# A change to a kernel

A Trainium2 kernel in raw Bass. Each change is traced through the code before it is run; then its result is given, and at the end why.

## The inputs

From the reference program:

~~~python
kernel_name = 'mk_decoder_preln_d1_seqx_r4_e3e38f'
~~~

The reference program's inputs, by name, type and shape:

~~~text
x: float32 [8, 112, 512]
ctx_2048: float32 [8, 375, 512]
L0_attn_Wq: float32 [512, 512]
L0_attn_Wkv: float32 [512, 256]
L0_attn_Wo: float32 [512, 512]
L0_attn_bo: float32 [512]
L0_xattn_q_w: float32 [512, 512]
L0_xattn_q_b: float32 [512]
L0_xattn_k_w: float32 [512, 512]
L0_xattn_k_b: float32 [512]
L0_xattn_v_w: float32 [512, 512]
L0_xattn_v_b: float32 [512]
L0_xattn_k_img_w: float32 [512, 512]
L0_xattn_k_img_b: float32 [512]
L0_xattn_v_img_w: float32 [512, 512]
L0_xattn_v_img_b: float32 [512]
L0_xattn_o_w: float32 [512, 512]
L0_xattn_o_b: float32 [512]
L0_xattn_norm_q_w: float32 [512]
L0_xattn_norm_k_w: float32 [512]
L0_xattn_norm_k_img_w: float32 [512]
L0_ffn_Wg: float32 [8, 512, 512]
L0_ffn_Wu: float32 [8, 512, 512]
L0_ffn_Wd: float32 [8, 512, 512]
L0_ffn_Wr: float32 [512, 8]
L0_ffn_temperature: float32 [1]
~~~

## The kernel

This version passes the check below. Parts that the changes do not touch are left out, as marked.

~~~python
from contextlib import ExitStack
import numpy as np
import concourse.bass as bass
from concourse import mybir
F32 = mybir.dt.float32
F32R = mybir.dt.float32r
ALU = mybir.AluOpType
ACT = mybir.ActivationFunctionType
AX = mybir.AxisListType
P = 128
B, S, D = 8, 112, 512
C = D // P
NH, HD = 16, 32
G = 4
R = NH // G
# ... lines 16 to 18 left out
KEYS = IMGP + TXT
TILE = [P, P, KEYS - 2 * P]
CKEYS = 3 * P
# ... lines 22 to 27 left out
NTOK = B * S
# ... lines 29 to 38 left out
def due(value):
    return not isinstance(value, int) or value > 0
# ... lines 41 to 47 left out
        self.start, self.per = self.base + self.n, per
# ... lines 49 to 52 left out
def decoder(nc, x, ctxT, ctx_txt, ctx_last, wkv, wo_attn, bo8, wkT, wkiT, wvT, wviT, wqT, woT, ob, cols,
            wg, wu, wd, wr, out):
    with ExitStack() as ctx:
        base = 16640
        end = 229368
        def at(name, offset, shape, dt=F32):
            size = int(np.prod(shape[1:])) * 4
            assert base + offset + size <= end and offset % 32 == 0, (name, offset, size)
            return nc.alloc_sbuf_tensor_at(name, list(shape), dt, offset=base + offset)
# ... lines 62 to 75 left out
        rm = at("rm", 1920, [S, B])
        meanT = at("meanT", 1952, [P, C, B])
        vT = at("vT", 2080, [P, B])
        vrep = at("vrep", 2112, [P, G, B])
        mcorr = at("mcorr", 2240, [P, B])
        vlast = at("vlast", 2496, [B, D])
        tril = at("tril", 5120, [P, E, E])
        KT0, VV0, QF0 = 5376, 5376 + 48128, 5376 + 48128 + 49152
        KT = at("KT", KT0, [P, C, B, KEYS])
        VV = at("VV", VV0, [P, B, 3, D])
        wk_hi, wk_lo = pair("wk", VV0, [P, C, D])
        txt_raw = [at(f"txt_raw{t}", VV0 + 16384 + 7552 * t, [P, C, TXTN]) for t in range(2)]
        txt_hi, txt_lo = pair("txt", VV0 + 31488, [P, C, TXTN])
        A0 = QF0
        wki_hi, wki_lo = pair("wki", A0, [P, C, D])
        wv_hi, wv_lo = pair("wv", A0 + 16384, [P, C, D])
        wvi_hi, wvi_lo = pair("wvi", A0 + 32768, [P, C, D])
        woA = at("woA", A0 + 32768, [P, G, D])
        wvA = at("wvA", A0 + 40960, [P, C, P])
        rep = at("rep", A0 + 43008, [P, G, R, HD])
        o8 = at("o8", A0 + 45056, [B, D])
        CT0 = A0 + 49152
# ... lines 98 to 103 stand in the diff
        sel = at("sel", CT0 + 16384, [B, B, S])
        QF = at("QF", QF0, [P, C, NTOK])
        X1 = QF0 + 14336
        xt1_hi, xt1_lo = pair("xt1", X1, [P, C, NTOK])
# ... lines 108 to 115 stand in the diff
        nmax, psums, prec = (at(n, 4544 + 128 * i, [S, G, R, 2]) for i, n in enumerate(("nmax", "psums", "prec")))
        nmr = at("nmr", 4928, [S, B])
        wo_raw = at("wo_raw", QF0 + 28672, [P, C, D])
        prob = [at(f"prob{i}", QF0 + 36864 + 6016 * i, [S, R, KEYS]) for i in range(4)]
        wo_hi, wo_lo = pair("wo", QF0 + 60928, [P, C, D])
        ks_hi, ks_lo = zip(*(pair(f"ks{i}", X1 + 66560 + 3008 * i, [P, KEYS]) for i in range(2)))
        vs_hi, vs_lo = zip(*(pair(f"vs{i}", X1 + 72576 + 3072 * i, [P, 3, P]) for i in range(2)))
        xn2 = [at(f"xn2_{i}", KT0 + 43008 + 2048 * i, [S, D]) for i in range(2)]
        X0 = (end - base - 16384) // 32 * 32
        X = at("X", X0, [S, B, D])
        ot_hi, ot_lo = zip(*(pair(f"ot{i}", VV0 + 16384 + 3584 * i, [P, C, S]) for i in range(4)))
        r0 = QF0 + 77312
        zT = at("zT", X1, [E, NTOK])
        wr_hi, wr_lo = pair("wr", r0, [P, C, WRP])
        rank2 = at("rank2", r0 + 2304, [P, NT, E, E])
        z, inh, dist, zone, fb, rnk = (at(n, r0 + 4096 + 224 * i, [P, NT, E])
                                       for i, n in enumerate(("z", "inh", "dist", "zone", "fb", "rnk")))
        s1, s2 = (at(n, r0 + 5440 + 32 * i, [P, NT]) for i, n in enumerate(("s1", "s2")))
        xt_hi, xt_lo = pair("xt", KT0, [P, C, NTOK])
        acc = at("acc", KT0 + 28672, [P, NT, D])
        silu = [at(f"silu{i}", KT0 + 43008 + 2048 * i, [P, 4 * P]) for i in range(2)]
        wtok = at("wtok", KT0 + 47104, [P, NT, E])
        h_hi, h_lo = pair("h", QF0, [P, FC, NTOK])
        e_raw = [at(f"e_raw{i}", QF0 + 28672 + 8192 * i, [P, C, D]) for i in range(3)]
        eu, ed, eg = ([pair(f"{n}{i}", (VV0, QF0 + 53248)[i] + 16384 * k, [P, C, D]) for i in range(2)]
                      for k, n in enumerate(("eu", "ed", "eg")))
        hf = [at(f"hf{i}", QF0 + 102400 + 2048 * i, [P, 4 * P]) for i in range(2)]
        ps = ctx.enter_context(nc.psum_tensor("ps", [P, 8, 512], F32))
        (d_wk, d_x, d_small, d_attn, d_wq, d_ob, d_wo, d_acc, d_wr, d_out, d_vl) = (
            sem(n) for n in ("d_wk", "d_x", "d_small", "d_attn", "d_wq", "d_ob", "d_wo", "d_acc", "d_wr", "d_out", "d_vl"))
        d_txt = [sem(f"d_txt{t}") for t in range(2)]
        d_w = [sem(f"d_w{i}") for i in range(2)]
        d_ctx = [sem(f"d_ctx{i}") for i in range(2)]
# ... lines 149 to 178 left out
        ctx_hi_done = sem("ctx_hi_done")
        ctx_lo_done = sem("ctx_lo_done")
# ... lines 181 to 186 left out
        k_fin = sem("k_fin")
        vl_mm = sem("vl_mm")
        vl_done = sem("vl_done")
        wq_hi_done = sem("wq_hi_done")
        wq_lo_done = sem("wq_lo_done")
# ... lines 192 to 197 left out
        q_sum = sem("q_sum")
        qss_mm = sem("qss_mm")
        qx_done = sem("qx_done")
        qr_done = sem("qr_done")
        q_fin = sem("q_fin")
        ob_done = sem("ob_done")
        qs_zero = sem("qs_zero")
        sk_qhi = sem("sk_qhi")
        sk_hi = sem("sk_hi")
        sk_klo = sem("sk_klo")
        sk_qlo = sem("sk_qlo")
        s_mm = sem("s_mm")
# ... lines 210 to 252 left out
        ds = bass.ds
        def row(t, b):
            return t[:, ds(b, 1), :].rearrange("p a n -> p (a n)")
        def mm3(pe, o, wh, wl, xh, xl, first, last):
            pe.matmul(o, wh, xh, start=first, stop=False)
            pe.matmul(o, wh, xl, start=False, stop=False)
            return pe.matmul(o, wl, xh, start=False, stop=last)
# ... lines 260 to 265 left out
        n_acc = 1 + sum(1 for i in range(1, NTOK) if i % S == 0 or i % P == 0)
        block = ctx.enter_context(nc.Block())
        @block.sync
        def _(sp):
            sp.dma_start(wk_raw[:], wkT).then_inc(d_wk, 16)
            sp.dma_start(txt_raw[0][:], ctx_txt[0]).then_inc(d_txt[0], 16)
            sp.dma_start(X[:], x.rearrange("b q d -> q b d")).then_inc(d_x, 16)
            sp.dma_start(col[:], cols).then_inc(d_small, 16)
            sp.dma_start(wr_raw[:], wr.rearrange("(c p) e -> p c e", p=P)).then_inc(d_wr, 16)
            sp.dma_start(txt_raw[1][:], ctx_txt[1]).then_inc(d_txt[1], 16)
            sp.dma_start(wvA[:], wkv.rearrange("(c p) n -> p c n", p=P)[:, :, P:2 * P]).then_inc(d_attn, 16)
            sp.dma_start(woA[:], wo_attn.rearrange("(g p) n -> p g n", p=P)).then_inc(d_attn, 16)
            sp.dma_start(o8[:], bo8).then_inc(d_attn, 16)
            sp.dma_start(w_slot[0][:], wkiT).then_inc(d_w[0], 16)
            sp.dma_start(w_slot[1][:], wvT).then_inc(d_w[1], 16)
            sp.wait_ge(w_lo_done, 1)
            sp.dma_start(w_slot[0][:], wviT).then_inc(d_w[0], 16)
            sp.wait_ge(wk_lo_done, 1)
            def load_ctx(b, i, par):
                if due(b - 1):
                    sp.wait_ge(ctx_lo_done, b - 1)
                sp.dma_start(ctx_raw[par][:], ctxT[ds(b, 1)].rearrange("a p c n -> (a p) c n")).then_inc(d_ctx[par], 16)
# ... lines 288 to 298 stand in the diff
            for b in range(B):
                sp.dma_start(VV[0:1, b, 2, :], vlast[b:b + 1, :]).then_inc(d_vl, 16)
            sp.wait_ge(q_mm, 2 * C)
            sp.dma_start(wo_raw[:], woT).then_inc(d_wo, 16)
            sp.wait_ge(wo_lo_done, 1)
            def load_e(e, i, par):
                for k, w in enumerate((wg, wu, wd)):
                    if due(3 * e + k - 2):
                        sp.wait_ge(e_lo_done, 3 * e + k - 2)
                    if isinstance(e, int) and 3 * e + k == 1:
                        sp.wait_ge(t_mm, 3 * B * G)
                    sp.dma_start(e_raw[k][:], w[ds(e, 1)].rearrange("a (c p) n -> p (a c) n", p=P)).then_inc(d_e[k], 16)
            load_e(0, 0, 0)
            flat = 0
            while flat < NTOK:
                b, s = divmod(flat, S)
                t, p = divmod(flat, P)
                n = min(S - s, P - p)
                if s == 0:
                    sp.wait_ge(x2_done, b + 1)
                sp.dma_start(acc[p:p + n, t, :], X[s:s + n, b, :]).then_inc(d_acc, 16)
                flat += n
            load_e(1, 0, 1)
            pairs(sp, 1, E // 2, load_e)
            for j in range(NT):
                if due(NT * (E - 1) + j + 1):
                    sp.wait_ge(acc_done, NT * (E - 1) + j + 1)
                sp.dma_start(out[j * P:(j + 1) * P, :], acc[:, j, :]).then_inc(d_out, 16)
            sp.wait_ge(d_out, 16 * NT)
        @block.tensor
        def _(pe):
            def ktxt(u):
# ... lines 331 to 333 left out
                if due(u - 3):
# ... lines 335 to 368 left out
            for b in range(B):
                if due(b - 3):
                    pe.wait_ge(x1_done, b - 3)
                pe.matmul(ps[0:S, 4 + b % 4, :], sel[:, b, :], o8[:, :], start=True, stop=True).then_inc(a5_mm, 1)
            def sumsq(b):
                pe.wait_ge(k_sum, b + 1)
                if due(b):
                    pe.wait_ge(kx_done, b)
                pe.matmul(ps[:, 7, 0:KEYS], ones[:, :], ksum[:, :], start=True, stop=True).then_inc(ss_mm, 1)
            def values(b, par, t, last=False):
                if due(3 * b + t - 2):
                    pe.wait_ge(v_evac, 3 * b + t - 2)
                wh, wl = (wv_hi, wv_lo) if t == 2 else (wvi_hi, wvi_lo)
                for k in range(C):
                    mm = mm3(pe, ps[:, 4 + t, :], ctx_hi[par][:, k, t * P:(t + 1) * P],
                             ctx_lo[par][:, k, t * P:(t + 1) * P], wh[:, k, :], wl[:, k, :], k == 0, k == C - 1)
                mm.then_inc(vl_mm if last else v_mm, 1)
            def project(b, i, par, first=False):
                pe.wait_ge(ctx_lo_done, b + 1)
                for c in range(C):
                    pe.wait_ge(k_evac, 5 + 4 * b + c)
                    for k in range(C):
                        mm = mm3(pe, ps[:, c, 0:IMGP], wki_hi[:, k, c * P:(c + 1) * P], wki_lo[:, k, c * P:(c + 1) * P],
                                 ctx_hi[par][:, k, 0:IMGP], ctx_lo[par][:, k, 0:IMGP], k == 0, k == C - 1)
# ... lines 393 to 402 left out
            pe.wait_ge(ctx_lo_done, B + 1)
            values(B, 0, 0, True)
            sumsq(B - 1)
            def transpose_x(b, src, bank, done, free, out_sem):
                pe.wait_ge(done, b + 1)
                if due(b - 1):
# ... lines 409 to 414 left out
            def qsumsq(h):
                pe.wait_ge(q_sum, h + 1)
                pe.wait_ge(q_evac, 4 * h + 1)
                pe.matmul(ps[:, 2 + 2 * h, 0:HALF], ones[:, :], qsum[:, :], start=True, stop=True).then_inc(qss_mm, 1)
            for b in range(B // 2):
                transpose_x(b, xn1, b % 2, xn1_done, xt1_lo_done, x1t_mm)
            pe.wait_ge(wq_lo_done, 1)
            for u in range(2 * C):
                h, c = divmod(u, C)
                bank = 2 + 2 * h + c
                pe.wait_ge(xt1_lo_done, B // 2 * (h + 1))
                if u == 2:
                    pe.wait_ge(v_evac, 3 * B)
                    pe.wait_ge(vl_done, 1)
                if bank == 7:
                    pe.wait_ge(kx_done, B)
                if h == 1 and c < 2:
                    pe.wait_ge(q_evac, 3 + c)
                for k in range(C):
                    mm = mm3(pe, ps[:, bank, 0:HALF], wq_hi[:, k, c * P:(c + 1) * P], wq_lo[:, k, c * P:(c + 1) * P],
                             xt1_hi[:, k, h * HALF:(h + 1) * HALF], xt1_lo[:, k, h * HALF:(h + 1) * HALF],
                             k == 0, k == C - 1)
# ... lines 437 to 445 stand in the diff
                pe.wait_ge(sk_qlo, 4 * n + 4)
                if due(8 * (n - 1) + 4 * a + 4):
                    pe.wait_ge(exp_done, 8 * (n - 1) + 4 * a + 4)
                s = g % 2
                for r in (2 * a, 2 * a + 1):
                    rows, o = slice(HD * r, HD * r + HD), ps[0:S, r, 0:KEYS]
                    pe.matmul(o, qs_hi[s][:, r, :], ks_hi[s][:, :], start=True, stop=False)
                    pe.matmul(o, qs_hi[s][:, r, :], ks_lo[s][:, :], start=False, stop=False)
                    mm = pe.matmul(o, qs_lo[s][rows, :], ks_hi[s][rows, :], start=False, stop=True)
                mm.then_inc(s_mm, 1)
            def turn(n, g, t):
                m = 3 * n + t
                pe.wait_ge(norm_done, 4 * n + 4)
                if due(m - 1):
                    pe.wait_ge(pt_lo_done, m - 1)
                k = TILE[t]
                for r in range(R):
                    mm = pe.transpose(ps[0:k, 4 + (g + t) % 2, r * S:(r + 1) * S], prob[g][:, r, t * P:t * P + k],
                                      ident[0:S, 0:S])
                mm.then_inc(t_mm, 1)
            def pv(n, g, t):
# ... lines 467 to 469 left out
                if due(4 * (n - 1)):
                    pe.wait_ge(diag_done, 4 * (n - 1))
                k, v, p, o = TILE[t], g % 2, t, ps[:, 6 + g % 2, 0:R * S]
                mm = mm3(pe, o, vs_hi[v][0:k, t, :], vs_lo[v][0:k, t, :], pt_hi[p][0:k, :], pt_lo[p][0:k, :],
                         t == 0, t == 2)
                mm.then_inc(pv_mm, 1)
            def project_out(b):
                pe.wait_ge(ot_lo_done, b + 1)
                if due(b - 3):
                    pe.wait_ge(x2_done, b - 3)
                for k in range(C):
                    mm = mm3(pe, ps[0:S, b % 4, :], ot_hi[b % 4][:, k, :], ot_lo[b % 4][:, k, :],
                             wo_hi[:, k, :], wo_lo[:, k, :], k == 0, k == C - 1)
                mm.then_inc(o_mm, 1)
            def attend(b, first=False, last=False):
                for g in range(G):
                    n = 4 * b + g
                    for t in range(3):
                        turn(n, g, t)
                        if t < 2 and not (last and g + 2 >= G):
                            scores(n + 2, (g + 2) % G, t)
                        if not (first and 3 * g + t < 2):
                            back = (t - 2) // 3
                            pv(n + back, (g + back) % G, (t - 2) % 3)
            pe.wait_ge(qx_done, 1)
# ... lines 495 to 500 stand in the diff
            with pe.Fori(1, B - 1) as b:
                attend(b)
            attend(B - 1, last=True)
            pe.wait_ge(wo_lo_done, 1)
            pe.wait_ge(exp_done, 8 * B * G)
            project_out(0)
            pv(B * G - 1, G - 1, 1)
            project_out(1)
            pv(B * G - 1, G - 1, 2)
            def logits(h):
                pe.wait_ge(wr_lo_done, 1)
                pe.wait_ge(xt_lo_done, B // 2 * (h + 1))
                pe.wait_ge(diag_done, 4 * B * G)
                for k in range(C):
                    mm = mm3(pe, ps[0:WRP, 6 + h, 0:HALF], wr_hi[:, k, :], wr_lo[:, k, :],
                             xt_hi[:, k, h * HALF:(h + 1) * HALF], xt_lo[:, k, h * HALF:(h + 1) * HALF], k == 0, k == C - 1)
                mm.then_inc(z_mm, 1)
            for b in range(2, B + 2):
                if b < B:
                    project_out(b)
                if b == B:
# ... lines 522 to 528 left out
            def gate_up(e, par, part, c):
                n = 8 * e + 4 * part + c
                t0, nt = PART[part]
                if due(n - 1):
# ... lines 533 to 538 left out
            def down(e, par, part):
                pe.wait_ge(h_lo_done, 8 * e + 4 * part + 4)
                for j in range(4 * part, (4, NT)[part]):
                    d = NT * e + j
                    if due(d - 1):
# ... lines 544 to 548 left out
            def expert(e, i, par, last=False):
# ... lines 550 to 556 left out
                if not last:
# ... lines 558 to 578 left out
        def _(act):
            own = Count()
            act.preload_act_table_set("natural_log_exp_and_others")
            def hi(o, i):
                return act.activation(o, i, ACT.Copy)
            def root(r, t):
                act.activation(r, t, ACT.Ln).then_inc(act_own, 1)
                act.wait_ge(act_own, own.next())
                return act.activation(r, r, ACT.Exp, scale=-0.5)
            act.wait_ge(d_wk, 16)
            hi(wk_hi[:], wk_raw[:]).then_inc(wk_hi_done, 1)
            act.wait_ge(d_txt[0], 16)
            hi(txt_hi[:], txt_raw[0][:]).then_inc(txt_hi_done, 1)
            def ktxt_out(u):
                t, c = divmod(u, C)
                act.wait_ge(ktxt_mm, u + 1)
                act.activation(KT[:, c, t * TB:(t + 1) * TB, IMGP:KEYS],
                               ps[:, c, 0:TXTN].rearrange("p (b n) -> p b n", b=TB), ACT.Identity,
                               bias=col[:, KB + c:KB + c + 1]).then_inc(k_evac, 1)
            act.wait_ge(d_small, 16)
            for u in range(3):
                ktxt_out(u)
            act.wait_ge(ktxt_mm, 4)
            act.wait_ge(d_txt[1], 16)
            act.wait_ge(txt_lo_done, 1)
            hi(txt_hi[:], txt_raw[1][:]).then_inc(txt_hi_done, 1)
            ktxt_out(3)
            act.wait_ge(ln0_x, 1)
            root(lnr0[:], lnx[:]).then_inc(ln0_r, 1)
            act.wait_ge(d_w[0], 16)
            hi(wki_hi[:], w_slot[0][:]).then_inc(w_hi_done, 1)
            ktxt_out(4)
            act.wait_ge(d_w[1], 16)
            hi(wv_hi[:], w_slot[1][:]).then_inc(w_hi_done, 1)
            for u in range(5, 8):
                ktxt_out(u)
            act.wait_ge(a5_mm, B)
            act.wait_ge(d_w[0], 32)
            hi(wvi_hi[:], w_slot[0][:]).then_inc(w_hi_done, 1)
            def split_ctx(b, par, count, n=CKEYS):
                if due(count):
# ... lines 620 to 626 stand in the diff
            root(lnr0[:], lnx[:]).then_inc(ln1_r, 1)
            def read_project(b, i, par, first=False, last=False):
                if last:
                    split_ctx(B, 0, 16 * (B // 2 + 1), P)
                else:
                    split_ctx(b + 1, 1 - par, 16 * (i + 1 + par))
                for c in range(C):
                    act.wait_ge(ktxt_mm, 2 * C + C * b + c + 1)
                    act.activation(KT[:, c, ds(b, 1), 0:IMGP].rearrange("p a n -> p (a n)"), ps[:, c, 0:IMGP],
                                   ACT.Identity, bias=col[:, KIB + c:KIB + c + 1]).then_inc(k_evac, 1)
                if not first:
                    if due(b):
                        act.wait_ge(kx_done, b)
                    act.activation(kr0[:], kx[:], ACT.Ln).then_inc(act_own, 1)
                    act.wait_ge(act_own, own.next())
                    act.activation(kr0[:], kr0[:], ACT.Exp, scale=-0.5).then_inc(kr_done, 1)
                for t in range(3):
                    act.wait_ge(v_mm, 3 * b + t + 1)
                    act.activation(VV[:, ds(b, 1), t, :].rearrange("p a n -> p (a n)"), ps[:, 4 + t, :],
                                   ACT.Copy).then_inc(v_evac, 1)
            read_project(0, 0, 0, True)
            read_project(1, 0, 1)
            with act.Fori(1, B // 2 - 1) as i:
                own.enter(i, 1, 2)
                for par in range(2):
                    read_project(2 * i + par, i, par)
            own.leave(B // 2 - 2)
            read_project(B - 2, B // 2 - 1, 0)
# ... lines 655 to 660 stand in the diff
                act.wait_ge(x1t_mm, b + 1)
                hi(xt1_hi[:, :, b * S:(b + 1) * S], ps[:, b % 2, 0:C * S].rearrange("p (c n) -> p c n", c=C))\
                    .then_inc(xt1_hi_done, 1)
            for b in range(B // 2):
                xt1_hi_part(b)
            for u in range(2 * C):
                h, c = divmod(u, C)
                act.wait_ge(q_mm, u + 1)
                act.activation(QF[:, c, h * HALF:(h + 1) * HALF], ps[:, 2 + 2 * h + c, 0:HALF], ACT.Identity,
                               bias=col[:, QB + c:QB + c + 1]).then_inc(q_evac, 1)
                if h == 0:
                    xt1_hi_part(B // 2 + c)
# ... lines 673 to 690 stand in the diff
                    act.wait_ge(pv_mm, 3 * n - 3)
                act.activation(vs_hi[g % 2][:, :, :],
                               VV[:, ds(b, 1), :, g * P:(g + 1) * P].rearrange("p a t n -> p (a t) n"),
                               ACT.Copy).then_inc(vs_hi_done, 1)
            def exps(n, g, a):
                act.wait_ge(max_done, 4 * n + 2 * a + 2)
                if due(3 * n - 9):
                    act.wait_ge(t_mm, 3 * n - 9)
                for r in (2 * a, 2 * a + 1):
                    for kind, (k0, k1) in enumerate(((0, IMG), (IMGP, KEYS))):
                        act.activation(prob[g][:, r, k0:k1], ps[0:S, r, k0:k1], ACT.Exp, bias=nmax[:, g, r, kind:kind + 1],
                                       accum_out=psums[:, g, r, kind:kind + 1]).then_inc(exp_done, 1)
            def pt_hi_part(n, g, t):
                m, k = 3 * n + t, TILE[t]
                act.wait_ge(t_mm, m + 1)
                if due(m - 2):
                    act.wait_ge(pv_mm, m - 2)
                hi(pt_hi[t][0:k, :], ps[0:k, 4 + (g + t) % 2, 0:R * S]).then_inc(pt_hi_done, 1)
            def split_o(b):
                if due(b - 3):
                    act.wait_ge(o_mm, b - 3)
                hi(ot_hi[b % 4][:, :, :], QF[:, :, b * S:(b + 1) * S]).then_inc(ot_hi_done, 1)
            def attend(b, last=False):
                for g in range(G):
                    n = 4 * b + g
                    pt_hi_part(n, g, 0)
                    stage_v(b, g)
                    if not last or g + 3 < G:
                        stage_kq(b + (g + 3) // G, (g + 3) % G)
                    if last and g == G - 1:
                        split_o(1)
                    pt_hi_part(n, g, 1)
                    if not last or g + 2 < G:
                        exps(n + 2, (g + 2) % G, 0)
                    elif g == 2:
                        act.wait_ge(d_wo, 16)
                        hi(wo_hi[:], wo_raw[:]).then_inc(wo_hi_done, 1)
                    elif g == G - 1:
                        split_o(2)
                    pt_hi_part(n, g, 2)
                    if not last or g + 2 < G:
# ... lines 732 to 749 stand in the diff
            with act.Fori(1, B - 1) as b:
                attend(b)
            attend(B - 1, last=True)
            def split_e(e, par, k, count):
                if due(count):
                    act.wait_ge(d_e[k], count)
                w = (eg, eu, ed)[k]
                act.activation(w[par][0][:], e_raw[k][:], ACT.Copy).then_inc(e_hi_done, 1)
            for b in range(1, B + 3):
                if b >= 3:
                    c = b - 3
                    act.wait_ge(x2t_mm, c + 1)
                    hi(xt_hi[:, :, c * S:(c + 1) * S], ps[:, 4 + c % 2, 0:C * S].rearrange("p (c n) -> p c n", c=C))\
                        .then_inc(xt_hi_done, 1)
                if b + 2 < B:
                    split_o(b + 2)
                if b <= B:
                    c = b - 1
                    act.wait_ge(ln2_x, b)
                    root(lnr0[:, c:b], lnx[:, c:b]).then_inc(ln2_r, 1)
                    act.wait_ge(ln2_done, b)
                    if due(c - 1):
# ... lines 772 to 776 left out
                if b == 6:
                    act.wait_ge(wr_zero, 1)
                    act.wait_ge(d_wr, 16)
                    hi(wr_hi[:, :, 0:E], wr_raw[:, :, :]).then_inc(wr_hi_done, 1)
                if b == B:
                    act.wait_ge(z_mm, 1)
                    act.activation(zT[:, 0:HALF], ps[0:E, 6, 0:HALF], ACT.Copy).then_inc(zt_done, 1)
            act.wait_ge(z_mm, 2)
            act.activation(zT[:, HALF:NTOK], ps[0:E, 7, 0:HALF], ACT.Copy).then_inc(zt_done, 1)
# ... lines 786 to 790 left out
            def unit(n, nt):
                act.wait_ge(gate_mm, n + 1)
                if due(n - 1):
                    act.wait_ge(hf_done, n - 1)
                return nt
            def gate_up(e, part, c, first=False):
# ... lines 797 to 801 left out
                if due(NT * e - 3 if part == 0 else NT * e):
                    act.wait_ge(down_mm, NT * e - 3 if part == 0 else NT * e)
                hi(h_hi[:, c, t0:t0 + nt], hf[c % 2][:, 0:nt]).then_inc(h_hi_done, 1)
            def expert(e, i, par, last=False):
                for c in range(1, FC):
                    gate_up(e, 0, c)
                    if not last:
                        if due(NT * e):
# ... lines 810 to 813 left out
                if not last:
# ... lines 815 to 824 left out
        def _(dve):
            own = Count()
            def lo(o, i, hi_):
                return dve.tensor_tensor(o, i, f(hi_), ALU.subtract)
# ... lines 829 to 845 left out
            lo(wk_lo[:], wk_raw[:], wk_hi[:]).then_inc(wk_lo_done, 1)
            dve.wait_ge(txt_hi_done, 1)
            lo(txt_lo[:], txt_raw[0][:], txt_hi[:]).then_inc(txt_lo_done, 1)
# ... lines 849 to 857 left out
            lo(txt_lo[:], txt_raw[1][:], txt_hi[:]).then_inc(txt_lo_done, 1)
            dve.wait_ge(d_small, 16)
            dve.tensor_scalar(qscale[:], col[:, NQ:NQ + C], float(HD) ** -0.5, None, ALU.mult).then_inc(dve_own, 1)
# ... lines 861 to 864 left out
            dve.tensor_copy(rep[:], ident[:].rearrange("p (g d) -> p g d", g=G).unsqueeze(2).to_broadcast([P, G, R, HD]))\
# ... lines 866 to 873 left out
            lo(wki_lo[:], w_slot[0][:], wki_hi[:]).then_inc(w_lo_done, 1)
# ... lines 875 to 879 left out
            lo(wv_lo[:], w_slot[1][:], wv_hi[:]).then_inc(w_lo_done, 1)
# ... lines 881 to 886 left out
            lo(wvi_lo[:], w_slot[0][:], wvi_hi[:]).then_inc(w_lo_done, 1)
            dve.wait_ge(ctx_hi_done, 1)
            lo(ctx_lo[0][:], ctx_raw[0][:], ctx_hi[0][:]).then_inc(ctx_lo_done, 1)
            dve.wait_ge(x1_done, B)
            ln_sums(range(B))
            dve.tensor_scalar(lnx[:], mv[:, :, 1], LN_EPS, None, ALU.add).then_inc(ln1_x, 1)
            dve.wait_ge(ln1_r, 1)
            refine(rstd[:], lnr0[:], lna[:], lnx[:]).then_inc(dve_own, 1)
            dve.wait_ge(dve_own, own.next())
            def key_norm(b):
                dve.wait_ge(ss_mm, b + 1)
                if due(b):
                    dve.wait_ge(kr_done, b)
                dve.tensor_scalar(kx[:], ps[:, 7, 0:KEYS], 1.0 / D, RMS_EPS, ALU.mult, ALU.add).then_inc(kx_done, 1)
                dve.wait_ge(kr_done, b + 1)
                refine(ka[:], kr0[:], ka[:], kx[:]).then_inc(dve_own, 1)
                dve.wait_ge(dve_own, own.next())
                for c in range(C):
                    for k0, k1, w in ((0, IMGP, NKI), (IMGP, KEYS, NK)):
                        kt = KT[:, c, ds(b, 1), k0:k1].rearrange("p a n -> p (a n)")
                        dve.scalar_tensor_tensor(kt, kt, col[:, w + c:w + c + 1], ka[:, k0:k1], ALU.mult, ALU.mult)\
                           .then_inc(k_fin, 1)
# ... lines 909 to 915 stand in the diff
                    key_norm(b - 1)
            project(0, 0, 0, True)
            project(1, 0, 1)
            with dve.Fori(1, B // 2 - 1) as i:
                own.enter(i, 1, 6)
                for par in range(2):
                    project(2 * i + par, i, par)
            own.leave(B // 2 - 2)
            project(B - 2, B // 2 - 1, 0)
            project(B - 1, B // 2 - 1, 1, last=True)
            def x1_norm(b):
                if due(b - 1):
                    dve.wait_ge(x1t_mm, b - 1)
                dve.tensor_scalar(xn1[b % 2][:], X[:, b, :], mv[:, b, 0:1], rstd[:, b:b + 1], ALU.subtract, ALU.mult)\
                   .then_inc(xn1_done, 1)
            def xt1_lo_part(b):
                dve.wait_ge(xt1_hi_done, b + 1)
                lo(xt1_lo[:, :, b * S:(b + 1) * S], ps[:, b % 2, 0:C * S].rearrange("p (c n) -> p c n", c=C),
                   xt1_hi[:, :, b * S:(b + 1) * S]).then_inc(xt1_lo_done, 1)
# ... lines 935 to 948 stand in the diff
                dve.wait_ge(qr_done, h + 1)
                refine(qa[:], qr0[:], qa[:], qx[:]).then_inc(dve_own, 1)
                dve.wait_ge(dve_own, own.next())
                for c in range(C):
                    qf = QF[:, c, h * HALF:(h + 1) * HALF]
                    dve.scalar_tensor_tensor(qf, qf, qscale[:, c:c + 1], qa[:], ALU.mult, ALU.mult).then_inc(q_fin, 1)
# ... lines 955 to 963 stand in the diff
                    dve.tensor_tensor(qsum[:], qf, qf, ALU.mult).then_inc(dve_own, 1)
                    dve.wait_ge(dve_own, own.next())
                else:
                    dve.tensor_tensor(qsq[:], qf, qf, ALU.mult).then_inc(dve_own, 1)
                    dve.wait_ge(dve_own, own.next())
                    ins = dve.tensor_tensor(qsum[:], qsum[:], qsq[:], ALU.add)
                    if c < C - 1:
                        ins.then_inc(dve_own, 1)
# ... lines 972 to 991 stand in the diff
                    dve.tensor_reduce(nmax[:, g, 2 * a:2 * a + 2, kind], ps[0:S, 2 * a:2 * a + 2, k0:k1], AX.X, ALU.max,
                                      negate=True).then_inc(max_done, 1)
            def reciprocals(n, g, a):
                dve.wait_ge(exp_done, 8 * n + 4 * a + 4)
                dve.reciprocal(prec[:, g, 2 * a:2 * a + 2, :], psums[:, g, 2 * a:2 * a + 2, :]).then_inc(rec_done, 1)
            def pt_lo_part(n, g, t):
                m, k, s = 3 * n + t, TILE[t], (g + t) % 2
                dve.wait_ge(pt_hi_done, m + 1)
                lo(pt_lo[t][0:k, :], ps[0:k, 4 + s, 0:R * S], pt_hi[t][0:k, :]).then_inc(pt_lo_done, 1)
            def diagonal(b, g):
                n = 4 * b + g
                dve.wait_ge(pv_mm, 3 * n + 3)
                for r in range(R):
                    rows = slice(HD * r, HD * r + HD)
                    dve.tensor_scalar(QF[rows, g, ds(b * S, S)], ps[rows, 6 + g % 2, r * S:(r + 1) * S], vbsum[rows, g:g + 1],
                                      None, ALU.add).then_inc(diag_done, 1)
            def attend(b, first=False, last=False):
                for g in range(G):
                    n = 4 * b + g
                    pt_lo_part(n, g, 0)
                    if not last or g + 1 < G:
                        reciprocals(n + 1, (g + 1) % G, 1)
                    if not last or g + 2 < G:
                        maxima(n + 2, (g + 2) % G, 0)
                    pt_lo_part(n, g, 1)
                    if not last or g + 2 < G:
                        maxima(n + 2, (g + 2) % G, 1)
                    if not last or g + 3 < G:
                        split_q(b + (g + 3) // G, (g + 3) % G)
                    pt_lo_part(n, g, 2)
                    if not last or g + 2 < G:
                        reciprocals(n + 2, (g + 2) % G, 0)
                    if not (first and g == 0):
                        diagonal(b - (g == 0), (g - 1) % G)
# ... lines 1026 to 1040 stand in the diff
            for a in range(2):
# ... lines 1042 to 1048 stand in the diff
            attend(B - 1, last=True)
            dve.wait_ge(s_mm, 2 * B * G)
            dve.memset(f(wr_hi[:]), 0.0).then_inc(dve_own, 1)
            dve.wait_ge(dve_own, own.next())
            dve.memset(f(wr_lo[:]), 0.0).then_inc(wr_zero, 1)
            diagonal(B - 1, 3)
            for b in range(1, B + 3):
                c = b - 1
                if b <= B:
                    dve.wait_ge(o_mm, b)
                    dve.tensor_tensor(X[:, c, :], ps[0:S, c % 4, :], X[:, c, :], ALU.add).then_inc(x2_done, 1)
                    dve.wait_ge(x2_done, b)
                    ln_sums([c])
                    dve.tensor_scalar(lnx[:, c:b], mv[:, c, 1:2], LN_EPS, None, ALU.add).then_inc(ln2_x, 1)
                if b >= 3:
                    t = b - 3
                    dve.wait_ge(xt_hi_done, t + 1)
                    lo(xt_lo[:, :, t * S:(t + 1) * S], ps[:, 4 + t % 2, 0:C * S].rearrange("p (c n) -> p c n", c=C),
                       xt_hi[:, :, t * S:(t + 1) * S]).then_inc(xt_lo_done, 1)
                if b == B - 1:
                    dve.wait_ge(wr_hi_done, 1)
                    dve.wait_ge(wr_zero, 1)
                    lo(wr_lo[:, :, 0:E], wr_raw[:, :, :], wr_hi[:, :, 0:E]).then_inc(wr_lo_done, 1)
# ... lines 1072 to 1140 left out
            def gate_up(e, part, c):
# ... lines 1142 to 1145 left out
                if due(n - 1):
                    dve.wait_ge(h_hi_done, n - 1)
                if due(n - 1):
# ... lines 1149 to 1152 left out
                lo(h_lo[:, c, t0:t0 + nt], hf[c % 2][:, 0:nt], h_hi[:, c, t0:t0 + nt]).then_inc(h_lo_done, 1)
            def add(e, par, part):
                for j in range(4 * part, (4, NT)[part]):
                    d = NT * e + j
                    dve.wait_ge(down_mm, d + 1)
                    if due(d - NT + 1):
                        dve.wait_ge(acc_done, d - NT + 1)
                    dve.scalar_tensor_tensor(acc[:, j, :], ps[:, 4 + (par + j) % 2, :],
                                             wtok[:, j, ds(e, 1)], acc[:, j, :], ALU.mult, ALU.add)\
                       .then_inc(acc_done, 1)
            def expert(e, i, par, last=False):
# ... lines 1164 to 1169 left out
                if not last:
# ... lines 1171 to 1179 left out
        def _(pool):
# ... lines 1181 to 1193 left out
            def square_sum(b, first=False):
                for c in range(C):
                    kt = KT[:, c, ds(b, 1), :].rearrange("p a n -> p (a n)")
                    pool.wait_ge(k_evac, 2 * C + C * b + c + 1)
                    if c == 0:
                        if due(b):
# ... lines 1200 to 1216 left out
            def add_bias(b):
                pool.wait_ge(xn1_done, b + 1)
                pool.tensor_tensor(X[:, b, :], X[:, b, :], ob_sb[:], ALU.add).then_inc(ob_done, 1)
# ... lines 1220 to 1222 left out
            for c in range(C):
                qf = QF[:, c, 0:HALF]
# ... lines 1225 to 1228 left out
                else:
# ... lines 1230 to 1235 left out
                    else:
                        ins.then_inc(q_sum, 1)
            pool.wait_ge(wq_lo_done, 1)
            for b in range(B // 2, B):
                add_bias(b)
            pool.wait_ge(ob_done, B)
            for i in range(2):
                pool.memset(f(qs_hi[i][:]), 0.0).then_inc(qs_zero, 1)
            pool.wait_ge(q_mm, 2 * C)
            pool.wait_ge(q_sum, 2)
# ... lines 1246 to 1249 left out
            def k_lo(b, g):
                n = 4 * b + g
                pool.wait_ge(sk_hi, 3 * n + 1)
                pool.tensor_tensor(ks_lo[g % 2][:, :], KT[:, g, ds(b, 1), :].rearrange("p a n -> p (a n)"),
                                   f(ks_hi[g % 2][:, :]), ALU.subtract).then_inc(sk_klo, 1)
            def v_lo(b, g):
                n = 4 * b + g
                pool.wait_ge(vs_hi_done, n + 1)
                pool.tensor_tensor(vs_lo[g % 2][:, :, :], VV[:, ds(b, 1), :, g * P:(g + 1) * P].rearrange("p a t n -> p (a t) n"),
# ... lines 1259 to 1265 left out
            def attend(b, last=False):
                for g in range(G):
                    n = 4 * b + g
                    v_lo(b, g)
                    if not last or g + 1 < G:
                        normalise(n + 1, (g + 1) % G, 1)
                    if not last or g + 3 < G:
                        k_lo(b + (g + 3) // G, (g + 3) % G)
                    if not last or g + 2 < G:
# ... lines 1275 to 1284 left out
            attend(B - 1, last=True)
            def o_lo(b):
                pool.wait_ge(ot_hi_done, b + 1)
                pool.tensor_tensor(ot_lo[b % 4][:, :, :], QF[:, :, b * S:(b + 1) * S], f(ot_hi[b % 4][:, :, :]), ALU.subtract)\
# ... lines 1289 to 1304 left out
NAMES = ("x", "ctxT", "ctx_txt", "ctx_last", "wkv", "wo_attn", "bo8", "wkT", "wkiT", "wvT", "wviT", "wqT", "woT", "ob",
         "cols", "wg", "wu", "wd", "wr")
def lay_out(i):
    c = np.asarray(i["ctx_2048"])
    t = c.transpose(0, 2, 1).reshape(B, C, P, CTX).transpose(0, 2, 1, 3)
    ctxT = np.zeros((B, P, C, CKEYS), c.dtype)
# ... lines 1311 to 1313 left out
    ctx_last = np.zeros((P, C, P), c.dtype)
    ctx_last[..., :B] = t[..., IMG - 1].transpose(1, 2, 0)
    def wT(w):
        return np.asarray(w).T.reshape(C, P, D).transpose(1, 0, 2)
# ... lines 1318 to 1323 left out
    arrays = (i["x"], ctxT, ctx_txt, ctx_last, i["L0_attn_Wkv"], i["L0_attn_Wo"],
              np.broadcast_to(np.asarray(i["L0_attn_bo"]), (B, D)),
              wT(i[x + "k_w"]), wT(i[x + "k_img_w"]), wT(i[x + "v_w"]), wT(i[x + "v_img_w"]), wT(i[x + "q_w"]),
              wT(i[x + "o_w"]), np.broadcast_to(np.asarray(i[x + "o_b"]), (S, D)), cols,
              i["L0_ffn_Wg"], i["L0_ffn_Wu"], i["L0_ffn_Wd"], i["L0_ffn_Wr"])
    return {n: np.ascontiguousarray(a) for n, a in zip(NAMES, arrays)}
def kernel(**inputs):
# ... lines 1331 to 1335 left out
    out = nc.dram_tensor("out", (NTOK, D), F32, kind="ExternalOutput").ap()
    decoder(nc, *args, out)
    r = run_bass_kernel_spmd(nc, [arrays], core_ids=[0])
    return r.results[0]["out"].reshape(B, S, D)
~~~

## The check

Each version is built for the chip and then run in the instruction-level simulator with its race detector on. The run must end, and the outputs must be finite and agree with the reference within bounds. A version can fail by a data race, a semaphore race, a deadlock, NaN or inf, wrong values, a read of memory that it has not written, or a refusal by the build. The simulator fills memory that was never written with NaN and refuses most reads of bytes that still belong to an earlier tile. The race detector takes semaphore waits and drains, with what follows from them, as order. Queue order serves between TensorE's matmuls and transposes, except in the row-tile case below; on another engine it does not order a compute instruction's write after an earlier compute instruction's read, whatever the distance. It also counts as data races, when nothing orders them, two engines on one PSUM bank and 32-partition quadrant, reads included; two matmuls from different row tiles of one tiling mode into one bank and quadrant; and two Pool instructions in which different Q7 cores both read or both write the same 16 partitions, the cores being counted from each operand's start partition. A wait on an engine's compute instruction covers its earlier compute instructions. Most reads of SBUF or PSUM bytes last written under another tensor's name are refused, padding included.

## Change 1, to the kernel above

~~~diff
--- before.py
+++ after.py
@@ -98,6 +98,7 @@
         ctx_hi, ctx_lo = zip(*(pair(f"ctx{i}", CT0 + 12288 * i, [P, C, CKEYS]) for i in range(2)))
         w_slot = [at(f"w_slot{i}", CT0 + 8192 * i, [P, C, D]) for i in range(2)]
         ctx_raw = [at(f"ctx_raw{i}", CT0 + 24576 + 6144 * i, [P, C, CKEYS]) for i in range(2)]
+        last_raw = at("last_raw", CT0 + 32768, [P, C, P])
         wk_raw = at("wk_raw", CT0 + 24576, [P, C, D])
         KS0 = CT0 + 36864
         ksq, ksum, kx, kr0, ka = (at(n, KS0 + 1504 * i, [P, KEYS]) for i, n in enumerate(("ksq", "ksum", "kx", "kr0", "ka")))
@@ -108,8 +109,8 @@
         wq_hi, wq_lo = pair("wq", X1 + 28672, [P, C, D])
         qsq, qsum, qx, qr0, qa = (at(n, X1 + 45056 + 1792 * i, [P, HALF]) for i, n in enumerate(("qsq", "qsum", "qx", "qr0", "qa")))
         xn1 = [at(f"xn1_{i}", X1 + 54016 + 2048 * i, [S, D]) for i in range(2)]
-        wq_raw = at("wq_raw", X1 + 58112, [P, C, D])
-        ob_sb = at("ob_sb", X1 + 66304, [S, D])
+        wq_raw = at("wq_raw", CT0 + 24576, [P, C, D])
+        ob_sb = at("ob_sb", X1 + 69632, [S, D])
         pt_hi, pt_lo = zip(*(pair(f"pt{i}", X1 + 3584 * i, [P, R * S]) for i in range(3)))
         qs_hi = [at(f"qs{i}_hi", X1 + 62976 + 1792 * i, [P, R, S], F32R) for i in range(2)]
         qs_lo = [at(f"qs{i}_lo", 2496 + 448 * i, [P, S], F32R) for i in range(2)]
@@ -288,11 +289,10 @@
             load_ctx(0, 0, 0)
             load_ctx(1, 0, 1)
             pairs(sp, 1, B // 2, load_ctx)
-            if due(B - 1):
-                sp.wait_ge(ctx_lo_done, B - 1)
-            sp.dma_start(ctx_raw[0][:, :, 0:P], ctx_last).then_inc(d_ctx[0], 16)
+            sp.wait_ge(ctx_lo_done, B)
+            sp.dma_start(last_raw[:], ctx_last).then_inc(d_ctx[0], 16)
+            sp.dma_start(wq_raw[:], wqT).then_inc(d_wq, 16)
             sp.wait_ge(vl_mm, 1)
-            sp.dma_start(wq_raw[:], wqT).then_inc(d_wq, 16)
             sp.dma_start(ob_sb[:], ob).then_inc(d_ob, 16)
             sp.wait_ge(vl_done, 1)
             sp.wait_ge(v_evac, 3 * B)
@@ -437,9 +437,8 @@
                 mm.then_inc(q_mm, 1)
                 if h == 0:
                     transpose_x(B // 2 + c, xn1, c % 2, xn1_done, xt1_lo_done, x1t_mm)
-                if u == C + 1:
+                if u == C:
                     qsumsq(0)
-            qsumsq(1)
             def scores(n, g, a):
                 pe.wait_ge(sk_hi, 3 * n + 3)
                 pe.wait_ge(sk_klo, n + 1)
@@ -495,6 +494,8 @@
             for n in range(2):
                 for a in range(2):
                     scores(n, n, a)
+                if n == 0:
+                    qsumsq(1)
             pe.wait_ge(qx_done, 2)
             pe.wait_ge(q_evac, 2 * C)
             attend(0, first=True)
@@ -620,7 +621,7 @@
                     act.wait_ge(d_ctx[par], count)
                 if due(3 * (b - 1)):
                     act.wait_ge(v_mm, 3 * (b - 1))
-                hi(ctx_hi[par][:, :, 0:n], ctx_raw[par][:, :, 0:n]).then_inc(ctx_hi_done, 1)
+                hi(ctx_hi[par][:, :, 0:n], (ctx_raw[par] if n == CKEYS else last_raw)[:]).then_inc(ctx_hi_done, 1)
             act.wait_ge(w_lo_done, 3)
             split_ctx(0, 0, 16)
             act.wait_ge(ln1_x, 1)
@@ -655,6 +656,15 @@
             read_project(B - 1, B // 2 - 1, 1, last=True)
             act.wait_ge(vl_mm, 1)
             act.activation(vlast[:], ps[0:B, 4, :], ACT.Copy).then_inc(vl_done, 1)
+            def stage_kq(b, g):
+                n = 4 * b + g
+                if due(2 * n - 2):
+                    act.wait_ge(s_mm, 2 * n - 2)
+                act.activation(ks_hi[g % 2][:, :], KT[:, g, ds(b, 1), :].rearrange("p a n -> p (a n)"),
+                               ACT.Copy).then_inc(sk_hi, 1)
+                for r in range(R // 2):
+                    rows = slice(HD * r, HD * r + HD)
+                    act.activation(qs_hi[g % 2][rows, r, :], QF[rows, g, ds(b * S, S)], ACT.Copy).then_inc(sk_hi, 1)
             act.wait_ge(d_wq, 16)
             hi(wq_hi[:], wq_raw[:]).then_inc(wq_hi_done, 1)
             def xt1_hi_part(b):
@@ -673,18 +683,16 @@
                 if u == 0:
                     act.wait_ge(kx_done, B)
                     root(kr0[:], kx[:]).then_inc(kr_done, 1)
-                if u == C + 1:
+                if u == C:
                     act.wait_ge(qx_done, 1)
                     root(qr0[:], qx[:]).then_inc(qr_done, 1)
-            def stage_kq(b, g):
-                n = 4 * b + g
-                if due(2 * n - 2):
-                    act.wait_ge(s_mm, 2 * n - 2)
-                act.activation(ks_hi[g % 2][:, :], KT[:, g, ds(b, 1), :].rearrange("p a n -> p (a n)"),
-                               ACT.Copy).then_inc(sk_hi, 1)
-                for r in range(R // 2):
-                    rows = slice(HD * r, HD * r + HD)
-                    act.activation(qs_hi[g % 2][rows, r, :], QF[rows, g, ds(b * S, S)], ACT.Copy).then_inc(sk_hi, 1)
+                if u == 2 * C - 2:
+                    act.wait_ge(k_fin, 8 * B)
+                    act.wait_ge(q_fin, C)
+                    act.wait_ge(qs_zero, 2)
+                    act.wait_ge(ob_done, B)
+                if u >= 2 * C - 2:
+                    stage_kq(0, u - (2 * C - 2))
             def stage_v(b, g):
                 n = 4 * b + g
                 if due(3 * n - 3):
@@ -732,18 +740,14 @@
                         exps(n + 2, (g + 2) % G, 1)
                     elif g == 2:
                         split_o(0)
-            act.wait_ge(k_fin, 8 * B)
-            act.wait_ge(q_fin, 4)
-            act.wait_ge(qs_zero, 2)
-            act.wait_ge(ob_done, B)
-            stage_kq(0, 0)
-            stage_kq(0, 1)
-            act.wait_ge(qx_done, 2)
-            root(qr0[:], qx[:]).then_inc(qr_done, 1)
             act.wait_ge(d_vl, 16 * B)
+            act.wait_ge(q_sum, 2)
             for n in range(2):
                 for a in range(2):
                     exps(n, n, a)
+                if n == 0:
+                    act.wait_ge(qx_done, 2)
+                    root(qr0[:], qx[:]).then_inc(qr_done, 1)
             stage_kq(0, 2)
             act.wait_ge(q_fin, 8)
             attend(0)
@@ -909,7 +913,8 @@
             def project(b, i, par, first=False, last=False):
                 n = P if last else CKEYS
                 dve.wait_ge(ctx_hi_done, b + 2)
-                lo(ctx_lo[1 - par][:, :, 0:n], ctx_raw[1 - par][:, :, 0:n], ctx_hi[1 - par][:, :, 0:n]).then_inc(ctx_lo_done, 1)
+                lo(ctx_lo[1 - par][:, :, 0:n], (last_raw if last else ctx_raw[1 - par])[:], ctx_hi[1 - par][:, :, 0:n])\
+                    .then_inc(ctx_lo_done, 1)
                 if not first:
                     if due(8 * (b - 1)):
                         dve.wait_ge(k_fin, 8 * (b - 1))
@@ -935,14 +940,13 @@
             dve.wait_ge(vl_mm, 1)
             x1_norm(0)
             x1_norm(1)
+            dve.wait_ge(wq_hi_done, 1)
+            lo(wq_lo[:], wq_raw[:], wq_hi[:]).then_inc(wq_lo_done, 1)
             for b in range(B):
                 xt1_lo_part(b)
                 if b + 2 < B:
                     x1_norm(b + 2)
-                if b == 1:
-                    dve.wait_ge(wq_hi_done, 1)
-                    lo(wq_lo[:], wq_raw[:], wq_hi[:]).then_inc(wq_lo_done, 1)
-                if b == 4:
+                if b == 3:
                     dve.wait_ge(k_fin, 8 * (B - 1))
                     key_norm(B - 1)
             def q_norm(h):
@@ -955,9 +959,28 @@
             def q_mean(h):
                 dve.wait_ge(qss_mm, h + 1)
                 dve.tensor_scalar(qx[:], ps[:, 2 + 2 * h, 0:HALF], 1.0 / D, RMS_EPS, ALU.mult, ALU.add).then_inc(qx_done, 1)
+            def split_q(b, g):
+                n = 4 * b + g
+                if due(2 * n - 2):
+                    dve.wait_ge(s_mm, 2 * n - 2)
+                for r in range(R // 2, R):
+                    rows = slice(HD * r, HD * r + HD)
+                    dve.tensor_copy(qs_hi[g % 2][rows, r, :], QF[rows, g, ds(b * S, S)]).then_inc(sk_qhi, 1)
+                for r in range(R):
+                    rows = slice(HD * r, HD * r + HD)
+                    if r == 0:
+                        dve.wait_ge(sk_hi, 3 * n + 3)
+                    if r == R // 2:
+                        dve.wait_ge(sk_qhi, 2 * n + 2)
+                    lo(qs_lo[g % 2][rows, :], QF[rows, g, ds(b * S, S)], qs_hi[g % 2][rows, r, :]).then_inc(sk_qlo, 1)
             q_mean(0)
             q_norm(0)
             for c in range(C):
+                if c == C - 1:
+                    dve.wait_ge(d_vl, 16 * B)
+                    dve.wait_ge(qs_zero, 2)
+                    dve.wait_ge(q_fin, C)
+                    split_q(0, 0)
                 qf = QF[:, c, HALF:NTOK]
                 dve.wait_ge(q_evac, C + c + 1)
                 if c == 0:
@@ -972,20 +995,6 @@
                         dve.wait_ge(dve_own, own.next())
                     else:
                         ins.then_inc(q_sum, 1)
-            def split_q(b, g):
-                n = 4 * b + g
-                if due(2 * n - 2):
-                    dve.wait_ge(s_mm, 2 * n - 2)
-                for r in range(R // 2, R):
-                    rows = slice(HD * r, HD * r + HD)
-                    dve.tensor_copy(qs_hi[g % 2][rows, r, :], QF[rows, g, ds(b * S, S)]).then_inc(sk_qhi, 1)
-                for r in range(R):
-                    rows = slice(HD * r, HD * r + HD)
-                    if r == 0:
-                        dve.wait_ge(sk_hi, 3 * n + 3)
-                    if r == R // 2:
-                        dve.wait_ge(sk_qhi, 2 * n + 2)
-                    lo(qs_lo[g % 2][rows, :], QF[rows, g, ds(b * S, S)], qs_hi[g % 2][rows, r, :]).then_inc(sk_qlo, 1)
             def maxima(n, g, a):
                 dve.wait_ge(s_mm, 2 * n + a + 1)
                 for kind, (k0, k1) in enumerate(((0, IMG), (IMGP, KEYS))):
@@ -1026,15 +1035,10 @@
                     if last and g == 2:
                         dve.wait_ge(wo_hi_done, 1)
                         lo(wo_lo[:], wo_raw[:], wo_hi[:]).then_inc(wo_lo_done, 1)
-            dve.wait_ge(d_vl, 16 * B)
-            dve.wait_ge(qs_zero, 2)
-            dve.wait_ge(q_fin, 4)
-            split_q(0, 0)
             split_q(0, 1)
-            dve.wait_ge(q_fin, 4)
-            q_mean(1)
             for a in range(2):
                 maxima(0, 0, a)
+            q_mean(1)
             q_norm(1)
             reciprocals(0, 0, 0)
             reciprocals(0, 0, 1)
@@ -1042,7 +1046,7 @@
                 maxima(1, 1, a)
             split_q(0, 2)
             reciprocals(1, 1, 0)
-            dve.wait_ge(q_fin, 8)
+            dve.wait_ge(q_fin, 2 * C)
             attend(0, first=True)
             with dve.Fori(1, B - 1) as b:
                 attend(b)
~~~

### Trace

1. Hunks in order.
- `last_raw` is added at CT0+32768.
- `wq_raw` moves to CT0+24576, and `ob_sb` to X1+69632.
- SP waits `ctx_lo_done` 8, then loads `last_raw` and `wq_raw`; `ob` stays behind `vl_mm`.
- PE issues `qsumsq(0)` at u=4, and `qsumsq(1)` after the scores of n=0.
- ACT's `split_ctx` reads `last_raw` for the short case. `stage_kq` moves up and runs at u=6 and 7 with four waits. The first `root(qr0)` moves to u=4, the second between exps(0) and exps(1). A `q_sum` 2 wait is added.
- DVE's `project` reads `last_raw`, `wq_lo` moves before the b loop, and key_norm(7) moves to b=3. split_q(0,0) moves inside the half-1 square loop. `q_mean(1)` follows maxima(0,0).

2. Layout relative to X1, with CT0 = QF0+49152 = X1+34816.
- `wq_raw` is 59392..67584, `last_raw` (2048 B) 67584..69632, `ob_sb` (2048 B) 69632..71680, and `ksq` starts at 71680. The three new places are disjoint and touch no k-sum buffer.
- Underneath are ctx_raw[0] 59392..65536 and ctx_raw[1] 65536..71680.
- Above come `qs_hi` 62976..66560, ks0 66560..69568, ks1 69568..72576.
- All are 32-byte aligned and below X.

3. Can the two DMAs overwrite contexts still in use? `ctx_lo_done` is 1 from the opening split, then project(b) makes it b+2. The value 8 therefore comes from project(6), which read context 7 in ctx_raw[1]. It had waited `ctx_hi_done` 8, so ACT's read is over too. Context 6 ended at count 7. Both raw buffers are free, closed by `sp.wait_ge(ctx_lo_done, B)`.

4. Count on `d_ctx[0]`: contexts 0, 2, 4, 6 give 64, and last gives 80. ACT waits 16*(8//2+1) = 80. The last DMA is issued only after context 7 was split, so it cannot feed the wait of 64. Shapes agree: [P, C, 128] on both sides. `last_raw` is written whole under its own name.

5. Does filling `wq_raw` early let the splits hit live weights? `wq_hi` at X1+28672..45056 covers wvi and ctx buffers that the last values matmul reads. ACT performs it after `act.wait_ge(vl_mm, 1)`, and DVE's `wq_lo` also follows its own `vl_mm` wait. PE's earlier matmuls are covered by that wait.

6. `ob_sb` and its successors. Its load is after `vl_mm`, when ctx_raw[1] is dead. Pool reads it in add_bias; ks_hi[1] (69568..71072) overwrites it at u=7. ACT at u=6 waits `ob_done` 8, which covers all eight reads. Pool's ks_lo[1] comes after its own `ob_done` wait. The `qs_hi` memsets overlap `wq_raw`; Pool waits `wq_lo_done` 1 first. ks_hi[0] overlaps `wq_raw` and `last_raw`, and the `qs_zero` 2 wait carries that order to ACT.

7. Does key_norm(7) at b=3 lock up? DVE has done xt1_lo_part(3) and x1_norm(5), and `wq_lo` is complete. PE u=0 needs `xt1_lo_done` 4 and `wq_lo_done` 1: both met. transpose_x(4) needs `xn1_done` 5, given at b=2. ACT evacuates u=0, runs xt1_hi_part(4), then waits `kx_done` 8, which key_norm gives before asking for `kr_done` 8. The chain moves.

8. u=4. PE writes bank 4, then `qsumsq(0)` writes bank 2, needing `q_evac` 1 and `q_sum` 1. Pool's half-0 sum needs `q_evac` 4, which ACT reaches at u=3. DVE finishes b=7 and does q_mean(0); ACT waits `qx_done` 1 after evacuating u=4. DVE then needs `qr_done` 1. No return edge.

9. u=6 and 7 against split_q(0,0). DVE squares c=0..2 on `q_evac` 5..7; count 7 is issued before ACT's new waits. `k_fin` 64 came from key_norm(7), `q_fin` 4 from q_norm(0), and the zeros and biases do not depend on ACT past here. stage_kq(0,0) raises `sk_hi` to 3, which releases split_q(0,0). ACT evacuates u=7, giving `q_evac` 8, so c=3 and `q_sum` 2 follow. The staged QF columns are 0:112, half 0, apart from the half-1 columns being written.
`qs_lo` lies over `vlast` (2496..4544); DVE's `d_vl` 128 wait precedes it, and SP reaches that DMA on `vl_done` and `v_evac` alone.

10. split_q(0,1) now carries no waits of its own for zeros, `q_fin` or `d_vl`. The waits in c=3 precede it on the same engine, and it needs `sk_hi` 6 from u=7. Lower-row inputs share start partitions HD*r, so the operands are legal.

11. Scores. Banks 0,1 held transposes, released by `xt1_lo_done` 8 at u=4; bank 2 by `qx_done` 1; bank 3 by `q_evac`. scores(0) needs `sk_klo` 1 from Pool after `q_mm` 8 and `q_sum` 2. `qsumsq(1)` writes bank 4 after `q_evac` 5. scores(1) wants `exp_done` 4 and 8, from exps(0), which ACT issues before waiting `qx_done` 2. DVE does maxima(0), then q_mean(1) on `qss_mm` 2, then q_norm(1) on `qr_done` 2, reciprocals, maxima(1). No cycle.
PE's `qx_done` 2 and `q_evac` 8 still precede turns in banks 4,5 and pv in 6,7.

12. Does exps(0) before the second root harm qx? prob[0] is 22528..28544; qsum/qx/qr0/qa occupy 46848..54016. prob[3] reaches 46592 across qsq, whose reads end by `q_sum` 2, waited by ACT. prob[0] covers xt1_lo, whose PE reads ended at q_mm 8. Clear. The own counters follow program order on both engines, since each `own.next()` stays beside its increment.

13. Pool's lines 1246-1249 and 1275-1284 are left out; nothing there is assumed beyond the unchanged k_lo and normalise calls.

14. No fault appeared. The riskiest access is stage_kq's early write of ks_hi[1] over `ob_sb`, closed by `act.wait_ge(ob_done, B)`; next is split_q(0,0) over `vlast`, closed by `dve.wait_ge(d_vl, 16 * B)`. The version is expected to pass.

Verdict before the run: it passes the check (chance of passing: 88 in 100).

### Result

The version passed the check.

## Why change 1 passed

A near version failed with a data race:

~~~text
RaceCondition: Single-core race (core 0)
WRITE(last_raw_94) without proper synchronization with prior op WRITE(ctx_raw1_93) that updates d_ctx1 to 64, but this WRITE only waited on d_ctx1 >= 48. Both are SDMA packets (numbered per (queue, engine) ring, over the whole run, in the order their producers registered them): prior is packets on HWDGE queue of SP (qSPDynamicHW) engines 0,1,2,3,4,5,6,7,8,9,10,11,12,13,14,15 (#19 on engine 0); current is packets on HWDGE queue of SP (qSPDynamicHW) engines 0,1,2,3,4,5,6,7,8,9,10,11,12,13,14,15 (#20 on engine 0): same ring (engine 0), but no packet from #19 up to (not including) #20 carries DMB  [cut]
[cut]
~~~

From that version to this one:

~~~diff
--- before.py
+++ after.py
@@ -290,6 +290,5 @@
             load_ctx(1, 0, 1)
             pairs(sp, 1, B // 2, load_ctx)
-            if due(B - 1):
-                sp.wait_ge(ctx_lo_done, B - 1)
+            sp.wait_ge(ctx_lo_done, B)
             sp.dma_start(last_raw[:], ctx_last).then_inc(d_ctx[0], 16)
             sp.dma_start(wq_raw[:], wqT).then_inc(d_wq, 16)
~~~

The tightest place is `last_raw` at `CT0 + 32768`. It takes 2048 bytes, up to CT0+34816, inside `ctx_raw[1]`, which spans CT0+30720 to CT0+36864. Its load must therefore follow the end of context 7.

`ctx_lo_done` reaches 1 at the opening split and b+2 in `project(b)`. Value 8 comes from `project(6)`, which split context 7 after `ctx_hi_done` 8. ACT had waited for `d_ctx[1]` 64 before that copy. `sp.wait_ge(ctx_lo_done, B)` thus implies that the context 7 load landed and that both reads are over.

The near version waited for `B - 1`, which is 7. That is context 6 in `ctx_raw[0]`, and for the other buffer it implies only context 5, `d_ctx[1]` 48. The message says exactly this: a write of `last_raw_94` against a write of `ctx_raw1_93` that brings `d_ctx1` to 64, with only 48 waited.

Both DMAs sit on SP's queue and the same rings. The message does not accept that as order. The Trainium skill's page on DMA bandwidth and descriptors agrees: an earlier DMA on one engine need not have finished writing, so the completion semaphore must be waited for. The wait of 8 also protects the `wq_raw` load, which covers all of `ctx_raw[0]` and the first 2048 bytes of `ctx_raw[1]`.

On a chip. No chip run of this version is shown, and a pass in the simulator leaves that open.

The trace in hindsight. The forecast was right. Step 3 decided it: count 8 belongs to context 7 and count 7 to context 6, which is the one-count difference from the near version.

Two slips, neither bearing on the result. Step 5, "`wq_hi` at X1+28672..45056": that range is the whole pair, 16384 bytes; `wq_hi` alone is 8192. Step 9, "on `vl_done` and `v_evac` alone": SP also passes `sp.wait_ge(ctx_lo_done, B)` and `sp.wait_ge(vl_mm, 1)` first.

The pass settles the reordering doubts of steps 7, 8, 9 and 11 for the checker. Step 13 names left-out Pool lines. Step 11's scores for n=0 and step 8's half-0 sum lean on Pool code that is only partly printed.

To carry over. When a DMA destination is moved into bytes of a double buffer, work out which slot those bytes belong to, and check that the wait before the DMA covers the last load and the last reads of that slot; issue on the same queue does not order the two writes.
